# A change to a kernel

A Trainium2 kernel in Tile for eight cores. Each change is traced through the code before it is run; then its result is given, and at the end why.

## The inputs

From the reference program:

~~~python
kernel_name = 'mk_macaron_d1_jaxref_r2_50e679'
~~~

The reference program's inputs, by name, type and shape, before any split over the cores:

~~~text
L0_attn_x: bfloat16 [4, 4096, 512]
L0_attn_qkv_w: bfloat16 [1536, 512]
L0_attn_qkv_b: bfloat16 [1536]
L0_attn_rpb: bfloat16 [16, 25]
L0_attn_proj_w: bfloat16 [512, 512]
L0_attn_proj_b: bfloat16 [512]
L0_ffn_weight: bfloat16 [512, 512]
L0_ffn_bias: bfloat16 [512]
~~~

## The kernel

This version passes the check below.

~~~python
import concourse.bass as bass
from concourse import mybir
from concourse.libnrt import PhysicalAddress, get_dma_mask_from_physical, logical_to_physical_core_id
from concourse.masks import make_identity
A = mybir.AluOpType
F32 = mybir.dt.float32
BF = mybir.dt.bfloat16
I16 = mybir.dt.int16
ET = mybir.EngineType
ACT = mybir.ActivationFunctionType
AX = mybir.AxisListType.X
NTOK = 16384
OWN = 2048
HALO = 6
LOC = OWN + 2 * HALO
QH = 52
QP = 2 * QH
NB = 10
KPAD = 2092
QPAD = NB * 2 * QP
SCALE = 32 ** -0.5
EPS = 1e-5
def input_shard_spec():
    return {}
def kernel(tc, ins, outs):
    nc = tc.nc
    xin = ins["L0_attn_x"].rearrange("b l d -> (b l) d")
    wqkv, bqkv = ins["L0_attn_qkv_w"], ins["L0_attn_qkv_b"]
    rpb, wp, bp = ins["L0_attn_rpb"], ins["L0_attn_proj_w"], ins["L0_attn_proj_b"]
    wf, bf = ins["L0_ffn_weight"], ins["L0_ffn_bias"]
    out = outs[0].rearrange("b l d -> (b l) d")
    pid = nc.partition_id()
    import contextlib
    with contextlib.ExitStack() as es:
        ec = es.enter_context
        const = ec(tc.sbuf_pool(name="const", bufs=1))
        big = ec(tc.sbuf_pool(name="big", bufs=1))
        wk = ec(tc.sbuf_pool(name="wk", bufs=2))
        sm = ec(tc.sbuf_pool(name="sm", bufs=4))
        cp = ec(tc.sbuf_pool(name="cp", bufs=2))
        xld = ec(tc.sbuf_pool(name="xld", bufs=4))
        pmm = ec(tc.psum_pool(name="pmm", bufs=2))
        ptr = ec(tc.psum_pool(name="ptr", bufs=2))
        psS = ec(tc.psum_pool(name="psS", bufs=2))
        pso = ec(tc.psum_pool(name="pso", bufs=2))
        def perm_view(ap):
            return ap.rearrange("p (b j) -> p j b", b=16)
        def jb(ap):
            return ap.rearrange("p (j b) -> p j b", b=16)
        gath = nc.dram_tensor("gath", [7, 8, 256, 512], BF)
        wfn = cp.tile([128, 4, 512], BF, name="wn")
        for rt in range(4):
            nc.sync.dma_start(out=wfn[:, rt, :], in_=wf[:, :].rearrange("(b j) i -> j b i", j=32)[8 * rt:8 * rt + 8])
        xcur = {}
        def load_x(g):
            t = xld.tile([128, 2, 512], BF, name="xs")
            nc.sync.dma_start(out=t[:], in_=xin[bass.ds(pid * OWN + 256 * g, 256), :].rearrange("(t p) d -> p t d", p=128))
            xcur[g] = t
        load_x(0)
        xh = big.tile([12, 512], BF, name="xh")
        nc.sync.dma_start(out=xh[0:6, :], in_=xin[bass.ds((pid + 7) % 8 * OWN + (OWN - 6), 6), :])
        nc.sync.dma_start(out=xh[6:12, :], in_=xin[bass.ds((pid + 1) % 8 * OWN, 6), :])
        load_x(1)
        wqn = {}
        def load_wq(c):
            t = cp.tile([128, 4, 512], BF, name="wn")
            nc.scalar.dma_start(out=t[:], in_=wqkv[512 * c:512 * c + 512, :].rearrange("(t p) d -> p t d", p=128))
            wqn[c] = t
        load_wq(0)
        bq = const.tile([128, 12], BF, name="bq")
        nc.scalar.dma_start(out=bq[:], in_=bqkv[:].rearrange("(t p) -> p t", p=128))
        rp = const.tile([16, 25], BF, name="rp")
        nc.scalar.dma_start(out=rp[:], in_=rpb[:, :])
        brow = const.tile([128, 2, 512], BF, name="brow")
        nc.scalar.dma_start(out=brow[:, 0, :], in_=bf[:].unsqueeze(0).broadcast_to([128, 512]))
        nc.scalar.dma_start(out=brow[:, 1, :], in_=bp[:].unsqueeze(0).broadcast_to([128, 512]))
        ident = const.tile([128, 128], BF, name="ident")
        make_identity(nc, ident[:])
        mhalf = const.tile([128, 1], F32, name="mhalf")
        nc.vector.memset(mhalf[:], -0.5)
        bqf = const.tile([128, 12], F32, name="bqf")
        nc.vector.tensor_copy(bqf[:], bq[:])
        hb = const.tile([128, 512], BF, name="hb")
        nc.gpsimd.tensor_scalar(jb(hb[:]), perm_view(brow[:, 0, :]), 0.5, None, A.mult)
        xnT = big.tile([128, 4, KPAD], BF, name="xnT")
        QT = big.tile([128, 4, QPAD], BF, name="QT")
        KT = big.tile([128, 4, KPAD], BF, name="KT")
        aT = QT
        x1 = big.tile([128, 16, 512], BF, name="x1")
        x1h = big.tile([128, 512], BF, name="x1h")
        nc.gpsimd.memset(xnT[:, :, LOC:KPAD], 0.0)
        nc.gpsimd.memset(QT[:, :, OWN:QPAD], 0.0)
        nc.gpsimd.memset(KT[:, :, LOC:KPAD], 0.0)
        NV = 3
        vbuf = []
        for i in range(NV):
            vb = big.tile([128, 16, 33], BF, name=f"vb{i}")
            nc.gpsimd.memset(vb[:, :, 32:33], 1.0)
            vbuf.append(vb)
        NE = 6
        ebuf = []
        en = [0]
        for i in range(NE):
            eb = big.tile([128, 428], BF, name=f"eb{i}")
            nc.gpsimd.memset(eb[:, 416:428], 1.0)
            ebuf.append(eb)
        N = 128
        scr = [nc.dram_tensor(f"scr{k}", [16, 64, N], BF) for k in range(2)]
        er = const.tile([16, 2, N], BF, name="er")
        nc.vector.memset(er[:], 0.0)
        exr = const.tile([16, 25], BF, name="exr")
        nc.scalar.activation(exr[:], rp[:], ACT.Exp)
        rev = const.tile([16, 25], BF, name="rev")
        for idx in range(25):
            nc.gpsimd.tensor_copy(rev[:, 24 - idx:25 - idx], exr[:, idx:idx + 1])
        nc.gpsimd.tensor_copy(er[:, 0, 0:1], rev[:, 18:19])
        nc.gpsimd.tensor_copy(er[:, 0, N - 12:N], rev[:, 6:18])
        nc.gpsimd.tensor_copy(er[:, 1, 0:7], rev[:, 18:25])
        nc.gpsimd.tensor_copy(er[:, 1, N - 18:N], rev[:, 0:18])
        for k in range(2):
            nc.scalar.dma_start(out=scr[k][:, :, :], in_=er[:, k, :].unsqueeze(1).broadcast_to([16, 64, N]))
        tmid = big.tile([128, 4, 4, QH], BF, name="tmid")
        tfull = big.tile([128, 4, 4, 6], BF, name="tfull")
        tfirst = big.tile([128, 4, 4, QH], BF, name="tfirst")
        tlast = big.tile([128, 4, 4, QH], BF, name="tlast")
        def toep(s, i0, n, j):
            flat = s[:, :, :].rearrange("h a n -> h (a n)")
            v = flat[:, 0:64 * (N - 1)].rearrange("h (p m) -> p h m", m=N - 1)
            return v[:, :, i0:i0 + n].rearrange("p (r j) m -> p r j m", j=4)[:, :, j, :]
        for j in range(4):
            for half in range(2):
                nc.sync.dma_start(out=tmid[64 * half:64 * half + 64, j, :, :], in_=toep(scr[0], 0, QH, j))
                nc.sync.dma_start(out=tfull[64 * half:64 * half + 64, j, :, :], in_=toep(scr[1], 14 * half, 6, j))
        pm = const.tile([128, 1], F32, name="pm")
        nc.gpsimd.memset(pm[:], 1.0)
        def keep(p0, lo, hi):
            nc.gpsimd.affine_select(out=pm[p0:p0 + 64, :], in_=pm[p0:p0 + 64, :], pattern=[[0, 1]], compare_op=A.is_ge,
                                    fill=0.0, base=-lo, channel_multiplier=1)
            nc.gpsimd.affine_select(out=pm[p0:p0 + 64, :], in_=pm[p0:p0 + 64, :], pattern=[[0, 1]], compare_op=A.is_ge,
                                    fill=0.0, base=hi, channel_multiplier=-1)
        keep(0, 6, 18)
        keep(64, 13, 25)
        var = big.tile([128, 2, 16, 6], BF, name="var")
        nc.vector.tensor_scalar(var[:, 0, :, :], tfull[:].rearrange("p j r i -> p (j r) i"), pm[:, 0:1], None, A.mult)
        for half, i0 in ((0, 0), (1, 14)):
            nc.vector.tensor_copy(var[64 * half:64 * half + 64, 1, :, :],
                                  tmid[64 * half:64 * half + 64].rearrange("p j r i -> p (j r) i")[:, :, i0:i0 + 6])
        sel = big.tile([128, 16, 6], BF, name="sel")
        nc.sync.dma_start(out=sel[0:64, :, :], in_=var[0:64, bass.ds(pid % 2, 1), :, :].rearrange("p o c i -> p (o c) i"))
        nc.sync.dma_start(out=sel[64:128, :, :], in_=var[64:128, bass.ds((pid + 1) % 2, 1), :, :].rearrange("p o c i -> p (o c) i"))
        nc.gpsimd.tensor_copy(tfirst[:], tmid[:])
        nc.gpsimd.tensor_copy(tlast[:], tmid[:])
        nc.gpsimd.tensor_copy(tfirst[0:64].rearrange("p j r i -> p (j r) i")[:, :, 0:6], sel[0:64, :, :])
        nc.gpsimd.tensor_copy(tlast[64:128].rearrange("p j r i -> p (j r) i")[:, :, 14:20], sel[64:128, :, :])
        def quant(st, y, P, G, rstd=None, post=1.0):
            ab = wk.tile([128, 2, 512], BF, name=f"ab{st}")
            yv = y[0:P, 0:G, :]
            nc.vector.tensor_scalar(ab[0:P, 0:G, :].bitcast(I16), yv.bitcast(I16), 0x7fff, None, A.bitwise_and)
            yield
            t = wk.tile([128, 2, 256], BF, name=f"tree{st}")
            nc.vector.tensor_tensor(t[0:P, 0:G, :], ab[0:P, 0:G, 0:256], ab[0:P, 0:G, 256:512], A.max)
            n = 128
            while n >= 16:
                nc.vector.tensor_tensor(t[0:P, 0:G, 0:n], t[0:P, 0:G, 0:n], t[0:P, 0:G, n:2 * n], A.max)
                n //= 2
            yield
            am = t[0:P, 0:G, 0:16]
            a = sm.tile([128, 2, 16], F32, name="a")
            av = a[0:P, 0:G, :]
            nc.vector.tensor_scalar(av, am, 1.0 / 7.5, 1e-30, A.mult, A.max)
            rf = sm.tile([128, 2, 16], F32, name="rf")
            nc.vector.reciprocal(rf[0:P, 0:G, :], av)
            d = sm.tile([128, 2, 16], BF, name="d")
            nc.vector.tensor_copy(d[0:P, 0:G, :], rf[0:P, 0:G, :])
            sb = sm.tile([128, 2, 16], BF, name="sb")
            sbv = sb[0:P, 0:G, :]
            yield
            v = wk.tile([128, 2, 512], BF, name=f"v{st}")
            for g in range(G):
                nc.gpsimd.tensor_tensor(jb(v[0:P, g, :]), jb(y[0:P, g, :]),
                                        d[0:P, g, :].unsqueeze(1).broadcast_to([P, 32, 16]), A.mult)
            yield
            if rstd is not None:
                s = sm.tile([128, 2, 16], F32, name="s")
                nc.gpsimd.tensor_tensor(s[0:P, 0:G, :], am, rstd[0:P, 0:G].unsqueeze(2).broadcast_to([P, G, 16]), A.mult)
                nc.gpsimd.tensor_scalar(sbv, s[0:P, 0:G, :], 1e-30, None, A.max)
            else:
                nc.gpsimd.tensor_scalar(sbv, av, post, None, A.mult)
            vv = v[0:P, 0:G, :]
            Mv = ab[0:P, 0:G, :]
            nc.vector.tensor_scalar(Mv.bitcast(I16), vv.bitcast(I16), 0x7f80, 0x40, A.bitwise_and, A.bitwise_or)
            nc.vector.tensor_scalar(Mv, Mv, 1.5, 16.0, A.max, A.mult)
            yield
            nc.vector.tensor_tensor(vv, vv, Mv, A.add)
            nc.vector.tensor_tensor(vv, vv, Mv, A.subtract)
            yield
            xd = v
            for g in range(G):
                nc.vector.tensor_tensor(jb(xd[0:P, g, :]), jb(v[0:P, g, :]),
                                        sb[0:P, g, :].unsqueeze(1).broadcast_to([P, 32, 16]), A.mult)
            yield
            return xd
        def run(*gens):
            live = [g for g in gens if g is not None]
            while live:
                for g in list(live):
                    try:
                        next(g)
                    except StopIteration:
                        live.remove(g)
        wfT = const.tile([128, 4, 512], BF, name="wfT")
        wqT = const.tile([128, 4, 1536], BF, name="wqT")
        wpT = const.tile([128, 4, 512], BF, name="wpT")
        def prep_wf(g):
            y = wk.tile([128, 2, 512], BF, name="y0")
            for u in range(2):
                nc.scalar.copy(jb(y[:, u, :]), perm_view(wfn[:, 2 * g + u, :]))
            yield
            wd = yield from quant(0, y, 128, 2, None, post=0.5)
            for u in range(2):
                ps = ptr.tile([128, 4, 128], BF, name="tr")
                for k in range(4):
                    nc.tensor.transpose(ps[:, k, :], wd[:, u, 128 * k:128 * k + 128], ident[:])
                nc.scalar.copy(wfT[:, :, 128 * (2 * g + u):128 * (2 * g + u) + 128], ps[:])
                yield
        def prep_wq(c):
            if c:
                load_wq(c)
            for rt in range(4 * c, 4 * c + 4):
                src = wk.tile([128, 512], BF, name="wpm")
                (nc.gpsimd.tensor_copy if rt % 2 else nc.vector.tensor_copy)(jb(src[:]), perm_view(wqn[c][:, rt % 4, :]))
                ps = ptr.tile([128, 4, 128], BF, name="tr")
                for k in range(4):
                    nc.tensor.transpose(ps[:, k, :], src[:, 128 * k:128 * k + 128], ident[:])
                nc.scalar.copy(wqT[:, :, 128 * rt:128 * rt + 128], ps[:])
                yield
        bpe = const.tile([128, 512], BF, name="bpe")
        def prep_wp():
            wpn = cp.tile([128, 4, 512], BF, name="wn")
            for rt in range(4):
                nc.scalar.dma_start(out=wpn[:, rt, :], in_=wp[:, :].rearrange("(b j) i -> j b i", j=32)[8 * rt:8 * rt + 8])
            for rt in range(4):
                ps = ptr.tile([128, 4, 128], BF, name="tr")
                for k in range(4):
                    nc.tensor.transpose(ps[:, k, :], wpn[:, rt, 128 * k:128 * k + 128], ident[:])
                nc.scalar.copy(wpT[:, :, 128 * rt:128 * rt + 128], ps[:])
                yield
            bvb = wk.tile([128, 4, 128], BF, name="bvb")
            nc.gpsimd.tensor_copy(bvb[:], bq[:, 8:12].unsqueeze(2).broadcast_to([128, 4, 128]))
            ps = pmm.tile([128, 512], F32, name="mm")
            for k in range(4):
                nc.tensor.matmul(ps[:], lhsT=bvb[:, k, :], rhs=wpT[:, k, :], start=(k == 0), stop=(k == 3))
            nc.vector.tensor_tensor(jb(bpe[:]), jb(ps[:]), perm_view(brow[:, 1, :]), A.add)
            yield
        def rstd_from(vals, P, G, scale, eps):
            ve = sm.tile([128, 2], F32, name="ve")
            nc.gpsimd.tensor_scalar(ve[0:P, 0:G], vals, scale, eps, A.mult, A.add)
            rs = sm.tile([128, 2], F32, name="rs")
            nc.gpsimd.tensor_tensor(rs[0:P, 0:G], ve[0:P, 0:G], mhalf[0:P, 0:1].broadcast_to([P, G]), A.pow)
            return rs
        Q2 = 7.5 * 7.5
        def ffn_mm(st, xd, P, G):
            ps = ptr.tile([128, 4, 2, 128], BF, name="tr")
            for g in range(G):
                for k in range(4):
                    nc.tensor.transpose(ps[:, k, g, 0:P], xd[0:P, g, 128 * k:128 * k + 128], ident[0:P, 0:P])
            xT = wk.tile([128, 4, 2, 128], BF, name=f"xT{st}")
            nc.scalar.copy(xT[:, :, 0:G, 0:P], ps[:, :, 0:G, 0:P])
            yield
            for g in range(G):
                po = pmm.tile([128, 512], F32, name="mm")
                for k in range(4):
                    nc.tensor.matmul(po[0:P, :], lhsT=xT[:, k, g, 0:P], rhs=wfT[:, k, :], start=(k == 0), stop=(k == 3))
                yield g, po
        res = {}
        def A1(g):
            halo = g < 0
            P, G = (12, 1) if halo else (128, 2)
            def src(u):
                return xh[:, :] if halo else xcur[g][:, u, :]
            mv = sm.tile([128, 2, 2], F32, name="mv")
            y = wk.tile([128, 2, 512], BF, name="y0")
            nm = sm.tile([128, 2], F32, name="nm")
            for u in range(G):
                st = sm.tile([128, 6], F32, name="st")
                nc.vector.bn_stats(st[0:P, :], src(u))
                nc.vector.bn_aggr(mv[0:P, u, :], st[0:P, :])
            nc.vector.tensor_scalar(nm[0:P, 0:G], mv[0:P, 0:G, 0], -1.0, None, A.mult)
            yield
            for u in range(G):
                nc.scalar.activation(jb(y[0:P, u, :]), perm_view(src(u)), ACT.Identity, bias=nm[0:P, u:u + 1])
            rs = rstd_from(mv[0:P, 0:G, 1], P, G, Q2, Q2 * EPS)
            yield
            xd = yield from quant(0, y, P, G, rs)
            xb = wk.tile([128, 2, 512], BF, name="xb")
            for u in range(G):
                nc.gpsimd.tensor_tensor(jb(xb[0:P, u, :]), perm_view(src(u)), jb(hb[0:P, :]), A.add)
            res["A", g] = (xd, xb)
        def A2(g):
            halo = g < 0
            P, G = (12, 1) if halo else (128, 2)
            xd, xb = res.pop(("A", g))
            sums = sm.tile([128, 2], F32, name="sums")
            ssq = sm.tile([128, 2], F32, name="ssq")
            nm2 = sm.tile([128, 2], F32, name="nm2")
            dsts = [x1h[0:P, :]] if halo else [x1[:, 2 * g + u, :] for u in range(G)]
            for it in ffn_mm(0, xd, P, G):
                if it is None:
                    yield
                    continue
                u, po = it
                nc.vector.scalar_tensor_tensor(dsts[u], po[0:P, :], 1.0, xb[0:P, u, :], A.mult, A.add, accum_out=sums[0:P, u:u + 1])
                yield
            nc.vector.tensor_scalar(nm2[0:P, 0:G], sums[0:P, 0:G], -1.0 / 512, None, A.mult)
            for u in range(G):
                jk = wk.tile([128, 512], BF, name="jk")
                nc.scalar.activation(jk[0:P, :], dsts[u], ACT.Square, bias=nm2[0:P, u:u + 1], accum_out=ssq[0:P, u:u + 1])
            yield
            rs2 = rstd_from(ssq[0:P, 0:G], P, G, 1.0 / 512, EPS)
            yield
            xn = wk.tile([128, 2, 512], BF, name="xn")
            for u in range(G):
                nc.vector.tensor_scalar(xn[0:P, u, :], dsts[u], nm2[0:P, u:u + 1], rs2[0:P, u:u + 1], A.add, A.mult)
            yield
            ps = ptr.tile([128, 4, 2, 128], BF, name="tr")
            for u in range(G):
                for k in range(4):
                    nc.tensor.transpose(ps[:, k, u, 0:P], xn[0:P, u, 128 * k:128 * k + 128], ident[0:P, 0:P])
            if halo:
                nc.scalar.copy(xnT[:, :, 0:6], ps[:, :, 0, 0:6])
                nc.scalar.copy(xnT[:, :, OWN + 6:OWN + 12], ps[:, :, 0, 6:12])
            else:
                c = 6 + 256 * g
                nc.scalar.copy(xnT[:, :, c:c + 256], ps[:].rearrange("p k u t -> p k (u t)"))
                for u in range(G):
                    nc.gpsimd.tensor_tensor(dsts[u], dsts[u], bpe[:], A.add)
            yield
        def B(g):
            c0, n = 6 + 256 * g, 256
            for r2 in range(2):
                ps = pmm.tile([128, 2, 256], F32, name="mm")
                for rr in range(2):
                    r = 2 * r2 + rr
                    for k in range(4):
                        nc.tensor.matmul(ps[:, rr, :], lhsT=wqT[:, k, 128 * r:128 * r + 128], rhs=xnT[:, k, c0:c0 + n],
                                         start=(k == 0), stop=(k == 3))
                for rr in range(2):
                    r = 2 * r2 + rr
                    nc.scalar.activation(QT[:, r, c0 - 6:c0 - 6 + n], ps[:, rr, :], ACT.Identity, bias=bqf[:, r:r + 1])
                yield
                ps = pmm.tile([128, 2, 256], F32, name="mm")
                for rr in range(2):
                    r = 4 + 2 * r2 + rr
                    for k in range(4):
                        nc.tensor.matmul(ps[:, rr, :], lhsT=wqT[:, k, 128 * r:128 * r + 128], rhs=xnT[:, k, c0:c0 + n],
                                         start=(k == 0), stop=(k == 3))
                nc.scalar.copy(KT[:, 2 * r2:2 * r2 + 2, c0:c0 + n], ps[:])
                yield
        def Bhalo():
            ps = pmm.tile([128, 4, 2, 6], F32, name="mm")
            for r in range(4):
                for e, c0 in enumerate((0, OWN + 6)):
                    for k in range(4):
                        nc.tensor.matmul(ps[:, r, e, :], lhsT=wqT[:, k, 512 + 128 * r:512 + 128 * r + 128],
                                         rhs=xnT[:, k, c0:c0 + 6], start=(k == 0), stop=(k == 3))
            for e, c0 in enumerate((0, OWN + 6)):
                nc.scalar.copy(KT[:, :, c0:c0 + 6], ps[:, :, e, :])
            yield
        def C(b):
            Es = []
            vbs = []
            for pr in range(2):
                q0 = QP * (2 * b + pr)
                vb = vbuf[(2 * b + pr) % NV]
                ps = pmm.tile([128, 512], F32, name="mm")
                for k in range(4):
                    for half in range(2):
                        s0 = q0 + QH * half
                        nc.tensor.matmul(ps[64 * half:64 * half + 64, :], lhsT=xnT[:, k, s0:s0 + 64],
                                         rhs=wqT[:, k, 1024:1536], start=(k == 0), stop=(k == 3))
                nc.scalar.copy(vb[:, :, 0:32], ps[:].rearrange("p (h d) -> p h d", h=16))
                vbs.append(vb)
                yield
            for jp in range(2):
                sp = [psS.tile([128, 2, 4, QH], F32, name="S") for _ in range(2)]
                for pr in range(2):
                    for r in range(4):
                        for half in range(2):
                            s0 = QP * (2 * b + pr) + QH * half
                            for jj in range(2):
                                j = 2 * jp + jj
                                nc.tensor.matmul(sp[jj][64 * half:64 * half + 64, pr, r, :],
                                                 lhsT=KT[32 * j:32 * j + 32, r, s0:s0 + 64],
                                                 rhs=QT[32 * j:32 * j + 32, r, s0:s0 + QH], start=True, stop=True)
                yield
                for jj in range(2):
                    j = 2 * jp + jj
                    Ef = ebuf[en[0] % NE]
                    en[0] += 1
                    E = Ef[:, 0:416].rearrange("p (a r q) -> p a r q", a=2, r=4)
                    nc.scalar.activation(E, sp[jj][:], ACT.Exp, scale=SCALE)
                    if b in (0, NB - 1):
                        for pr in range(2):
                            tab = tfirst if (b == 0 and pr == 0) else (tlast if (b == NB - 1 and pr == 1) else tmid)
                            nc.vector.tensor_tensor(E[:, pr], E[:, pr], tab[:, j], A.mult)
                    else:
                        nc.vector.tensor_tensor(E, E, tmid[:, j].unsqueeze(1).broadcast_to([128, 2, 4, QH]), A.mult)
                    Es.append(Ef)
                    yield
            for pr in range(2):
                q0 = QP * (2 * b + pr)
                at = wk.tile([128, 16, 32], BF, name="at")
                for hf in range(2):
                    po = pso.tile([128, 8, 33], F32, name="po")
                    for hh in range(8):
                        h = 8 * hf + hh
                        j, r = h % 4, h // 4
                        for half in range(2):
                            e0 = QH * (4 * pr + r)
                            nc.tensor.matmul(po[64 * half:64 * half + 64, hh, :], lhsT=Es[j][64 * half:64 * half + 64, e0:e0 + 64],
                                             rhs=vbs[pr][64 * half:64 * half + 64, h, :], start=True, stop=True)
                    rc = sm.tile([128, 8], F32, name="rc")
                    nc.vector.reciprocal(rc[:], po[:, :, 32])
                    nc.vector.tensor_tensor(at[:, 8 * hf:8 * hf + 8, :], po[:, :, 0:32],
                                            rc[:].unsqueeze(2).broadcast_to([128, 8, 32]), A.mult)
                    yield
                ps2 = ptr.tile([128, 4, 128], BF, name="tr")
                for k in range(4):
                    nc.tensor.transpose(ps2[:, k, :], at[:, 4 * k:4 * k + 4, :].rearrange("p h d -> p (h d)"), ident[:])
                for half in range(2):
                    nc.scalar.copy(aT[:, :, q0 + QH * half:q0 + QH * half + QH], ps2[:, :, 64 * half:64 * half + QH])
                yield
        def D1(t2):
            G = 2
            sums = sm.tile([128, 2], F32, name="sums")
            ssq = sm.tile([128, 2], F32, name="ssq")
            nm2 = sm.tile([128, 2], F32, name="nm2")
            x2 = wk.tile([128, 2, 512], BF, name="x2")
            y = wk.tile([128, 2, 512], BF, name="y1")
            for g in range(G):
                t = 2 * t2 + g
                ps = pmm.tile([128, 512], F32, name="mm")
                for k in range(4):
                    nc.tensor.matmul(ps[:], lhsT=aT[:, k, 128 * t:128 * t + 128], rhs=wpT[:, k, :], start=(k == 0), stop=(k == 3))
                nc.vector.scalar_tensor_tensor(x2[:, g, :], ps[:], 1.0, x1[:, t, :], A.mult, A.add, accum_out=sums[:, g:g + 1])
                yield
            nc.vector.tensor_scalar(nm2[:, 0:G], sums[:, 0:G], -1.0 / 512, None, A.mult)
            for g in range(G):
                nc.vector.tensor_scalar(y[:, g, :], x2[:, g, :], nm2[:, g:g + 1], None, A.add)
                jk = wk.tile([128, 512], BF, name="jk")
                nc.scalar.activation(jk[:], x2[:, g, :], ACT.Square, bias=nm2[:, g:g + 1], accum_out=ssq[:, g:g + 1])
            yield
            rs = rstd_from(ssq[:, 0:G], 128, G, Q2 / 512, Q2 * EPS)
            xd = yield from quant(1, y, 128, G, rs)
            for g in range(G):
                nc.gpsimd.tensor_tensor(x2[:, g, :], x2[:, g, :], hb[:], A.add)
            res["D", t2] = (xd, x2)
        def D2(t2):
            xd, x2 = res.pop(("D", t2))
            mine = cp.tile([128, 2, 512], BF, name="mine")
            for it in ffn_mm(1, xd, 128, 2):
                if it is None:
                    yield
                    continue
                g, po = it
                nc.vector.tensor_tensor(mine[:, g, :].rearrange("p (b j) -> p j b", b=16), jb(po[:]), jb(x2[:, g, :]), A.add)
                yield
            to_rank0(t2, mine)
            yield
        def to_rank0(c, mine):
            for arm in tc.SwitchCoreId([ET.Pool, ET.SP]):
                rank, base = arm.logical % 8, arm.logical - arm.logical % 8
                pas = [PhysicalAddress.from_phys(logical_to_physical_core_id(base + r, arm.node_id_4), node_id=arm.node_id_4)
                       for r in range(8)]
                masks = [get_dma_mask_from_physical(p.phys, pas[0].phys) for p in pas]
                if rank:
                    cc.remote_dma(gath[rank - 1, c].rearrange("(t p) d -> p t d", p=128), mine[:], remote_sem=cc.sems[c],
                                  pid=pas[0].pnc, routing_id=pas[0].rid, dma_engine_mask=masks[rank])
                else:
                    if c == 0:
                        cc.wait_entry_barrier(synchronizes=[gath[:, :, :, :]])
                    nc.sync.dma_start(out=out[256 * c:256 * c + 256, :].rearrange("(t p) d -> p t d", p=128), in_=mine[:])
                    cc.wait_inc(cc.sems[c], sum(m.bit_count() for m in masks[1:]), acquire=[gath[:, :, :, :]])
                    for r in range(7):
                        nc.sync.dma_start(out=out[OWN * (r + 1) + 256 * c:OWN * (r + 1) + 256 * c + 256, :], in_=gath[r, c])
        def chain(*gens):
            for g in gens:
                yield from g
        run(prep_wf(0))
        run(prep_wf(1), prep_wq(0))
        run(A1(-1), prep_wq(1))
        run(A1(0), prep_wq(2))
        run(A2(-1))
        run(prep_wp())
        bwin = {0: [0], 1: [1], 2: [2], 3: [3], 4: [4, 5], 5: [6], 6: [7], 7: [8, 9]}
        cc = ec(tc.collective(replica_groups=[list(range(8))], shared_outs=[gath[:, :, :, :]], sems=8))
        for s in range(1, 13):
            if s + 1 < 8:
                load_x(s + 1)
            gens = []
            if 0 <= s - 6 < 8:
                gens.append(D2(s - 6))
            if 0 <= s - 5 < 8:
                gens.append(D1(s - 5))
            if 0 <= s - 3 < 8:
                gens.append(chain(*[C(b) for b in bwin[s - 3]]))
            if s == 2:
                run(Bhalo())
            if 0 <= s - 2 < 8:
                gens.append(B(s - 2))
            if 0 <= s - 1 < 8:
                gens.append(A2(s - 1))
            if s < 8:
                gens.append(A1(s))
            run(*gens)
        run(D2(7))
~~~

## The check

Each version is built for the chip and then run in the instruction-level simulator with its race detector on. The run must end, and the outputs must be finite and agree with the reference within bounds. A version can fail by a data race, a semaphore race, a deadlock, NaN or inf, wrong values, a read of memory that it has not written, or a refusal by the build. The simulator fills memory that was never written with NaN and refuses most reads of bytes that still belong to an earlier tile. Tile gives a tile its slot at its first write; tiles of one tag take their slots in the order in which the code first writes them, while other ready work may be reordered; a deadlock over slots is found when the kernel is built. The race detector takes semaphore waits and drains, with what follows from them, as order. Queue order serves between TensorE's matmuls and transposes, except in the row-tile case below; on another engine it does not order a compute instruction's write after an earlier compute instruction's read, whatever the distance. It also counts as data races, when nothing orders them, two engines on one PSUM bank and 32-partition quadrant, reads included; two matmuls from different row tiles of one tiling mode into one bank and quadrant; and two Pool instructions in which different Q7 cores both read or both write the same 16 partitions, the cores being counted from each operand's start partition. A wait on an engine's compute instruction covers its earlier compute instructions. Most reads of SBUF or PSUM bytes last written under another tensor's name are refused, padding included.

## Change 1, to the kernel above

~~~diff
--- before.py
+++ after.py
@@ -36,7 +36,8 @@
         const = ec(tc.sbuf_pool(name="const", bufs=1))
         big = ec(tc.sbuf_pool(name="big", bufs=1))
         wk = ec(tc.sbuf_pool(name="wk", bufs=2))
-        sm = ec(tc.sbuf_pool(name="sm", bufs=4))
+        wa = ec(tc.sbuf_pool(name="wa", bufs=3))
+        sm = ec(tc.sbuf_pool(name="sm", bufs=6))
         cp = ec(tc.sbuf_pool(name="cp", bufs=2))
         xld = ec(tc.sbuf_pool(name="xld", bufs=4))
         pmm = ec(tc.psum_pool(name="pmm", bufs=2))
@@ -61,6 +62,7 @@
         nc.sync.dma_start(out=xh[0:6, :], in_=xin[bass.ds((pid + 7) % 8 * OWN + (OWN - 6), 6), :])
         nc.sync.dma_start(out=xh[6:12, :], in_=xin[bass.ds((pid + 1) % 8 * OWN, 6), :])
         load_x(1)
+        load_x(2)
         wqn = {}
         def load_wq(c):
             t = cp.tile([128, 4, 512], BF, name="wn")
@@ -81,7 +83,6 @@
         bqf = const.tile([128, 12], F32, name="bqf")
         nc.vector.tensor_copy(bqf[:], bq[:])
         hb = const.tile([128, 512], BF, name="hb")
-        nc.gpsimd.tensor_scalar(jb(hb[:]), perm_view(brow[:, 0, :]), 0.5, None, A.mult)
         xnT = big.tile([128, 4, KPAD], BF, name="xnT")
         QT = big.tile([128, 4, QPAD], BF, name="QT")
         KT = big.tile([128, 4, KPAD], BF, name="KT")
@@ -104,67 +105,63 @@
             eb = big.tile([128, 428], BF, name=f"eb{i}")
             nc.gpsimd.memset(eb[:, 416:428], 1.0)
             ebuf.append(eb)
-        N = 128
-        scr = [nc.dram_tensor(f"scr{k}", [16, 64, N], BF) for k in range(2)]
-        er = const.tile([16, 2, N], BF, name="er")
-        nc.vector.memset(er[:], 0.0)
-        exr = const.tile([16, 25], BF, name="exr")
-        nc.scalar.activation(exr[:], rp[:], ACT.Exp)
-        rev = const.tile([16, 25], BF, name="rev")
-        for idx in range(25):
-            nc.gpsimd.tensor_copy(rev[:, 24 - idx:25 - idx], exr[:, idx:idx + 1])
-        nc.gpsimd.tensor_copy(er[:, 0, 0:1], rev[:, 18:19])
-        nc.gpsimd.tensor_copy(er[:, 0, N - 12:N], rev[:, 6:18])
-        nc.gpsimd.tensor_copy(er[:, 1, 0:7], rev[:, 18:25])
-        nc.gpsimd.tensor_copy(er[:, 1, N - 18:N], rev[:, 0:18])
-        for k in range(2):
-            nc.scalar.dma_start(out=scr[k][:, :, :], in_=er[:, k, :].unsqueeze(1).broadcast_to([16, 64, N]))
         tmid = big.tile([128, 4, 4, QH], BF, name="tmid")
         tfull = big.tile([128, 4, 4, 6], BF, name="tfull")
         tfirst = big.tile([128, 4, 4, QH], BF, name="tfirst")
         tlast = big.tile([128, 4, 4, QH], BF, name="tlast")
-        def toep(s, i0, n, j):
-            flat = s[:, :, :].rearrange("h a n -> h (a n)")
-            v = flat[:, 0:64 * (N - 1)].rearrange("h (p m) -> p h m", m=N - 1)
-            return v[:, :, i0:i0 + n].rearrange("p (r j) m -> p r j m", j=4)[:, :, j, :]
-        for j in range(4):
-            for half in range(2):
-                nc.sync.dma_start(out=tmid[64 * half:64 * half + 64, j, :, :], in_=toep(scr[0], 0, QH, j))
-                nc.sync.dma_start(out=tfull[64 * half:64 * half + 64, j, :, :], in_=toep(scr[1], 14 * half, 6, j))
-        pm = const.tile([128, 1], F32, name="pm")
-        nc.gpsimd.memset(pm[:], 1.0)
-        def keep(p0, lo, hi):
-            nc.gpsimd.affine_select(out=pm[p0:p0 + 64, :], in_=pm[p0:p0 + 64, :], pattern=[[0, 1]], compare_op=A.is_ge,
-                                    fill=0.0, base=-lo, channel_multiplier=1)
-            nc.gpsimd.affine_select(out=pm[p0:p0 + 64, :], in_=pm[p0:p0 + 64, :], pattern=[[0, 1]], compare_op=A.is_ge,
-                                    fill=0.0, base=hi, channel_multiplier=-1)
-        keep(0, 6, 18)
-        keep(64, 13, 25)
-        var = big.tile([128, 2, 16, 6], BF, name="var")
-        nc.vector.tensor_scalar(var[:, 0, :, :], tfull[:].rearrange("p j r i -> p (j r) i"), pm[:, 0:1], None, A.mult)
-        for half, i0 in ((0, 0), (1, 14)):
-            nc.vector.tensor_copy(var[64 * half:64 * half + 64, 1, :, :],
-                                  tmid[64 * half:64 * half + 64].rearrange("p j r i -> p (j r) i")[:, :, i0:i0 + 6])
-        sel = big.tile([128, 16, 6], BF, name="sel")
-        nc.sync.dma_start(out=sel[0:64, :, :], in_=var[0:64, bass.ds(pid % 2, 1), :, :].rearrange("p o c i -> p (o c) i"))
-        nc.sync.dma_start(out=sel[64:128, :, :], in_=var[64:128, bass.ds((pid + 1) % 2, 1), :, :].rearrange("p o c i -> p (o c) i"))
-        nc.gpsimd.tensor_copy(tfirst[:], tmid[:])
-        nc.gpsimd.tensor_copy(tlast[:], tmid[:])
-        nc.gpsimd.tensor_copy(tfirst[0:64].rearrange("p j r i -> p (j r) i")[:, :, 0:6], sel[0:64, :, :])
-        nc.gpsimd.tensor_copy(tlast[64:128].rearrange("p j r i -> p (j r) i")[:, :, 14:20], sel[64:128, :, :])
-        def quant(st, y, P, G, rstd=None, post=1.0):
-            ab = wk.tile([128, 2, 512], BF, name=f"ab{st}")
+        def tables():
+            N = 128
+            scr = [nc.dram_tensor(f"scr{k}", [16, 64, N], BF) for k in range(2)]
+            er = const.tile([16, 2, N], BF, name="er")
+            nc.vector.memset(er[:], 0.0)
+            exr = const.tile([16, 25], BF, name="exr")
+            nc.scalar.activation(exr[:], rp[:], ACT.Exp)
+            rev = const.tile([16, 25], BF, name="rev")
+            for idx in range(25):
+                nc.gpsimd.tensor_copy(rev[:, 24 - idx:25 - idx], exr[:, idx:idx + 1])
+            nc.gpsimd.tensor_copy(er[:, 0, 0:1], rev[:, 18:19])
+            nc.gpsimd.tensor_copy(er[:, 0, N - 12:N], rev[:, 6:18])
+            nc.gpsimd.tensor_copy(er[:, 1, 0:7], rev[:, 18:25])
+            nc.gpsimd.tensor_copy(er[:, 1, N - 18:N], rev[:, 0:18])
+            for k in range(2):
+                nc.scalar.dma_start(out=scr[k][:, :, :], in_=er[:, k, :].unsqueeze(1).broadcast_to([16, 64, N]))
+            def toep(s, i0, n, j):
+                flat = s[:, :, :].rearrange("h a n -> h (a n)")
+                v = flat[:, 0:64 * (N - 1)].rearrange("h (p m) -> p h m", m=N - 1)
+                return v[:, :, i0:i0 + n].rearrange("p (r j) m -> p r j m", j=4)[:, :, j, :]
+            for j in range(4):
+                for half in range(2):
+                    nc.sync.dma_start(out=tmid[64 * half:64 * half + 64, j, :, :], in_=toep(scr[0], 0, QH, j))
+                    nc.sync.dma_start(out=tfull[64 * half:64 * half + 64, j, :, :], in_=toep(scr[1], 14 * half, 6, j))
+            pm = const.tile([128, 1], F32, name="pm")
+            nc.gpsimd.memset(pm[:], 1.0)
+            def keep(p0, lo, hi):
+                nc.gpsimd.affine_select(out=pm[p0:p0 + 64, :], in_=pm[p0:p0 + 64, :], pattern=[[0, 1]], compare_op=A.is_ge,
+                                        fill=0.0, base=-lo, channel_multiplier=1)
+                nc.gpsimd.affine_select(out=pm[p0:p0 + 64, :], in_=pm[p0:p0 + 64, :], pattern=[[0, 1]], compare_op=A.is_ge,
+                                        fill=0.0, base=hi, channel_multiplier=-1)
+            keep(0, 6, 18)
+            keep(64, 13, 25)
+            var = big.tile([128, 2, 16, 6], BF, name="var")
+            nc.vector.tensor_scalar(var[:, 0, :, :], tfull[:].rearrange("p j r i -> p (j r) i"), pm[:, 0:1], None, A.mult)
+            for half, i0 in ((0, 0), (1, 14)):
+                nc.vector.tensor_copy(var[64 * half:64 * half + 64, 1, :, :],
+                                      tmid[64 * half:64 * half + 64].rearrange("p j r i -> p (j r) i")[:, :, i0:i0 + 6])
+            sel = big.tile([128, 16, 6], BF, name="sel")
+            nc.sync.dma_start(out=sel[0:64, :, :], in_=var[0:64, bass.ds(pid % 2, 1), :, :].rearrange("p o c i -> p (o c) i"))
+            nc.sync.dma_start(out=sel[64:128, :, :], in_=var[64:128, bass.ds((pid + 1) % 2, 1), :, :].rearrange("p o c i -> p (o c) i"))
+            nc.gpsimd.tensor_copy(tfirst[:], tmid[:])
+            nc.gpsimd.tensor_copy(tlast[:], tmid[:])
+            nc.gpsimd.tensor_copy(tfirst[0:64].rearrange("p j r i -> p (j r) i")[:, :, 0:6], sel[0:64, :, :])
+            nc.gpsimd.tensor_copy(tlast[64:128].rearrange("p j r i -> p (j r) i")[:, :, 14:20], sel[64:128, :, :])
+        def quant(st, y, P, G, rstd=None, post=1.0, veng=None):
+            veng = veng or nc.gpsimd
+            ab = (wk if st else wa).tile([128, 2, 512], BF, name=f"ab{st}")
             yv = y[0:P, 0:G, :]
-            nc.vector.tensor_scalar(ab[0:P, 0:G, :].bitcast(I16), yv.bitcast(I16), 0x7fff, None, A.bitwise_and)
-            yield
-            t = wk.tile([128, 2, 256], BF, name=f"tree{st}")
-            nc.vector.tensor_tensor(t[0:P, 0:G, :], ab[0:P, 0:G, 0:256], ab[0:P, 0:G, 256:512], A.max)
-            n = 128
-            while n >= 16:
-                nc.vector.tensor_tensor(t[0:P, 0:G, 0:n], t[0:P, 0:G, 0:n], t[0:P, 0:G, n:2 * n], A.max)
-                n //= 2
-            yield
-            am = t[0:P, 0:G, 0:16]
+            amt = sm.tile([128, 2, 16], F32, name="am")
+            am = amt[0:P, 0:G, :]
+            nc.vector.tensor_reduce(am, yv.rearrange("p g (j b) -> p g b j", b=16), AX, A.max, apply_absolute_value=True)
+            yield
             a = sm.tile([128, 2, 16], F32, name="a")
             av = a[0:P, 0:G, :]
             nc.vector.tensor_scalar(av, am, 1.0 / 7.5, 1e-30, A.mult, A.max)
@@ -175,9 +172,9 @@
             sb = sm.tile([128, 2, 16], BF, name="sb")
             sbv = sb[0:P, 0:G, :]
             yield
-            v = wk.tile([128, 2, 512], BF, name=f"v{st}")
-            for g in range(G):
-                nc.gpsimd.tensor_tensor(jb(v[0:P, g, :]), jb(y[0:P, g, :]),
+            v = wa.tile([128, 2, 512], BF, name=f"v{st}")
+            for g in range(G):
+                veng.tensor_tensor(jb(v[0:P, g, :]), jb(y[0:P, g, :]),
                                         d[0:P, g, :].unsqueeze(1).broadcast_to([P, 32, 16]), A.mult)
             yield
             if rstd is not None:
@@ -212,11 +209,11 @@
         wqT = const.tile([128, 4, 1536], BF, name="wqT")
         wpT = const.tile([128, 4, 512], BF, name="wpT")
         def prep_wf(g):
-            y = wk.tile([128, 2, 512], BF, name="y0")
+            y = wk.tile([128, 2, 512], BF, name="y1")
             for u in range(2):
                 nc.scalar.copy(jb(y[:, u, :]), perm_view(wfn[:, 2 * g + u, :]))
             yield
-            wd = yield from quant(0, y, 128, 2, None, post=0.5)
+            wd = yield from quant(1, y, 128, 2, None, post=0.5, veng=nc.gpsimd if g else nc.vector)
             for u in range(2):
                 ps = ptr.tile([128, 4, 128], BF, name="tr")
                 for k in range(4):
@@ -228,7 +225,7 @@
                 load_wq(c)
             for rt in range(4 * c, 4 * c + 4):
                 src = wk.tile([128, 512], BF, name="wpm")
-                (nc.gpsimd.tensor_copy if rt % 2 else nc.vector.tensor_copy)(jb(src[:]), perm_view(wqn[c][:, rt % 4, :]))
+                nc.scalar.copy(jb(src[:]), perm_view(wqn[c][:, rt % 4, :]))
                 ps = ptr.tile([128, 4, 128], BF, name="tr")
                 for k in range(4):
                     nc.tensor.transpose(ps[:, k, :], src[:, 128 * k:128 * k + 128], ident[:])
@@ -273,13 +270,13 @@
                     nc.tensor.matmul(po[0:P, :], lhsT=xT[:, k, g, 0:P], rhs=wfT[:, k, :], start=(k == 0), stop=(k == 3))
                 yield g, po
         res = {}
-        def A1(g):
+        def A1(g, veng=None):
             halo = g < 0
             P, G = (12, 1) if halo else (128, 2)
             def src(u):
                 return xh[:, :] if halo else xcur[g][:, u, :]
             mv = sm.tile([128, 2, 2], F32, name="mv")
-            y = wk.tile([128, 2, 512], BF, name="y0")
+            y = wa.tile([128, 2, 512], BF, name="y0")
             nm = sm.tile([128, 2], F32, name="nm")
             for u in range(G):
                 st = sm.tile([128, 6], F32, name="st")
@@ -291,8 +288,8 @@
                 nc.scalar.activation(jb(y[0:P, u, :]), perm_view(src(u)), ACT.Identity, bias=nm[0:P, u:u + 1])
             rs = rstd_from(mv[0:P, 0:G, 1], P, G, Q2, Q2 * EPS)
             yield
-            xd = yield from quant(0, y, P, G, rs)
-            xb = wk.tile([128, 2, 512], BF, name="xb")
+            xd = yield from quant(0, y, P, G, rs, veng=veng)
+            xb = wa.tile([128, 2, 512], BF, name="xb")
             for u in range(G):
                 nc.gpsimd.tensor_tensor(jb(xb[0:P, u, :]), perm_view(src(u)), jb(hb[0:P, :]), A.add)
             res["A", g] = (xd, xb)
@@ -430,12 +427,12 @@
                 for half in range(2):
                     nc.scalar.copy(aT[:, :, q0 + QH * half:q0 + QH * half + QH], ps2[:, :, 64 * half:64 * half + QH])
                 yield
-        def D1(t2):
+        def D1(t2, veng=None):
             G = 2
             sums = sm.tile([128, 2], F32, name="sums")
             ssq = sm.tile([128, 2], F32, name="ssq")
             nm2 = sm.tile([128, 2], F32, name="nm2")
-            x2 = wk.tile([128, 2, 512], BF, name="x2")
+            x2 = wa.tile([128, 2, 512], BF, name="x2")
             y = wk.tile([128, 2, 512], BF, name="y1")
             for g in range(G):
                 t = 2 * t2 + g
@@ -451,7 +448,7 @@
                 nc.scalar.activation(jk[:], x2[:, g, :], ACT.Square, bias=nm2[:, g:g + 1], accum_out=ssq[:, g:g + 1])
             yield
             rs = rstd_from(ssq[:, 0:G], 128, G, Q2 / 512, Q2 * EPS)
-            xd = yield from quant(1, y, 128, G, rs)
+            xd = yield from quant(1, y, 128, G, rs, veng=veng)
             for g in range(G):
                 nc.gpsimd.tensor_tensor(x2[:, g, :], x2[:, g, :], hb[:], A.add)
             res["D", t2] = (xd, x2)
@@ -486,31 +483,34 @@
         def chain(*gens):
             for g in gens:
                 yield from g
-        run(prep_wf(0))
-        run(prep_wf(1), prep_wq(0))
-        run(A1(-1), prep_wq(1))
-        run(A1(0), prep_wq(2))
+        run(prep_wf(0), prep_wf(1), A1(0, nc.vector), prep_wq(0))
+        nc.gpsimd.tensor_scalar(jb(hb[:]), perm_view(brow[:, 0, :]), 0.5, None, A.mult)
+        run(A1(1), A1(-1), prep_wq(1), prep_wq(2))
+        tables()
+        run(A2(0), A1(2), prep_wp())
         run(A2(-1))
-        run(prep_wp())
         bwin = {0: [0], 1: [1], 2: [2], 3: [3], 4: [4, 5], 5: [6], 6: [7], 7: [8, 9]}
         cc = ec(tc.collective(replica_groups=[list(range(8))], shared_outs=[gath[:, :, :, :]], sems=8))
-        for s in range(1, 13):
+        for s in range(2, 13):
             if s + 1 < 8:
                 load_x(s + 1)
             gens = []
-            if 0 <= s - 6 < 8:
+            if s == 12:
+                gens += [D2(6), D2(7)]
+            elif s >= 6:
                 gens.append(D2(s - 6))
-            if 0 <= s - 5 < 8:
+            if s == 11:
+                gens += [D1(6, nc.vector), D1(7)]
+            elif 5 <= s < 11:
                 gens.append(D1(s - 5))
-            if 0 <= s - 3 < 8:
+            if 3 <= s < 11:
                 gens.append(chain(*[C(b) for b in bwin[s - 3]]))
             if s == 2:
                 run(Bhalo())
-            if 0 <= s - 2 < 8:
+            if s < 10:
                 gens.append(B(s - 2))
-            if 0 <= s - 1 < 8:
+            if s < 9:
                 gens.append(A2(s - 1))
-            if s < 8:
-                gens.append(A1(s))
+            if s < 7:
+                gens.append(A1(s + 1))
             run(*gens)
-        run(D2(7))
~~~

### Trace

1. The diff in order.
   - Pools: new `wa` pool with bufs=3, and `sm` goes from 4 to 6. A third early load, `load_x(2)`, takes one of 4 `xs` slots.
   - The `hb` write (`nc.gpsimd.tensor_scalar(jb(hb[:]), ...)`) is removed from the prologue.
   - The table code moves into `tables()`.
   - `quant`: the abs-and-max tree becomes one `tensor_reduce` into the F32 tag `am`. `ab0` and all `v` tiles move to `wa`, and `veng` picks the engine for `v`.
   - `prep_wf` uses tags `y1`, `ab1` and `v1`. `prep_wq` copies on ScalarE.
   - `A1`: `y0` and `xb` move to `wa`. `D1`: `x2` moves to `wa`. Both take `veng`.
   - Driver: new prologue runs, with the `hb` write placed after the first. The loop starts at s=2, A1 is one step further ahead, and D1(6), D1(7) and D2(6), D2(7) are paired.

2. `xs` slots. Loads 0, 1 and 2 come in the prologue, and s=2 loads 3, giving four slots. Load 4 at s=3 takes slot 0, whose last reader is A1(0)'s `xb` add in the prologue. A1(s+1) runs for s=2..6, that is groups 3..7, each loaded at the top of the same s. The last load is 7 at s=6. Closed.

3. `wn` slots (cp, 2). The order is wfn, wq0, wq1, wq2, wpn. `load_wq(1)` waits for wfn's readers in `prep_wf`, and `load_wq(2)` for wq0's readers; both sets come in the first run. wpn waits for `prep_wq(1)`, which ends in the second run. No cycle.

4. The new reduce. `yv.rearrange("p g (j b) -> p g b j", b=16)` has shape [P, G, 16, 32]. Reducing the last axis gives [P, G, 16], which matches `am`. The old tree halved 512 columns to 16, pairing columns with equal index mod 16, which is the same grouping b. A max rounds nothing, and absolute value replaces the 0x7fff mask. `am` is SBUF F32 and then feeds VectorE and GpSimd operations, and no PSUM operand appears. `ab` lost its first write, so who writes it now? `tensor_scalar(Mv.bitcast(I16), vv.bitcast(I16), 0x7f80, 0x40, ...)` writes the same [0:P, 0:G] before `Mv` is read. Closed.

5. Slots of `v0` and `xb` (3 each). First writes of `v0` come from A1(0), then A1(1) and A1(-1), then A1(2). The fourth takes A1(0)'s slot, whose last reader is A2(0)'s transpose block. A2(0) stands first in `run(A2(0), A1(2), prep_wp())`, so its transposes are issued in round 1, before A1(2) reaches its `v`. A2(0)'s `xb` reads are in rounds 2 and 3, while A1(2) writes `xb` in its last round. At s=2, A1(3) needs a slot while A1(1) is consumed by A2(1), and A1(-1) has been consumed by `run(A2(-1))`. Each release depends only on earlier work.

6. Does A2(0) read `bpe` before `prep_wp` writes it, now that both share a run? A2(0) yields at the `xT` copy (1), u=0 (2), u=1 (3), the squares (4), `rs2` (5) and `xn` (6). The `bpe[:]` adds come in round 7. `prep_wp` yields four times for rt, then writes `bpe` in round 5, so the write precedes the read in code order and Tile draws the dependency. `wfT` is complete after run 1. Closed by the count.

7. The tail. At s=11, D2(5) reads `x2` of group 5 while D1(6) and D1(7) write two more: three live tiles in three slots. `y1` has two tiles in two slots. `v1` holds groups 5, 6 and 7, which fits three. At s=12, D2(6) and D2(7) allocate two `mine` tiles from cp with 2 buffers, and each goes through its own `to_rank0(c, mine)` with `cc.sems[c]`. D2 covers 0..5 for s=6..11, then 6 and 7. C covers s=3..10, B s=2..9 and A2 s=2..8 for groups 1..7. All groups appear once.

8. The tables. `tables()` is called before the loop, and `tmid`, `tfirst` and `tlast` are first read in C(0) at s=3. `rp` is loaded in the prologue. The closure finds `const`, `big` and `nc`. Closed.

9. The moved `hb` write. Who reads `hb`, and is the first read after the write? Readers are A1's last lines, `nc.gpsimd.tensor_tensor(jb(xb[0:P, u, :]), perm_view(src(u)), jb(hb[0:P, :]), A.add)`, and D1's `x2` add. The first driver line is `run(prep_wf(0), prep_wf(1), A1(0, nc.vector), prep_wq(0))`. `run` drives each generator until `StopIteration`, so A1(0) reaches its end inside this call: after `xd = yield from quant(...)` it executes the `xb` loop for u=0 and u=1 and then stores `res["A", 0]`.

10. The only write of `hb` is `nc.gpsimd.tensor_scalar(jb(hb[:]), ...)` on the line after that `run`. Could the scheduler lift it above the reads? Dependencies come from tracing order, so a write traced after a read is a write-after-read, which holds the write behind the read. Does anything else fill `hb`? It is a bufs=1 const tile with its own name, and the prologue keeps only the allocation `hb = const.tile([128, 512], BF, name="hb")`. The remaining `hb[` uses are reads. So A1(0)'s two `xb` adds read all 128 partitions of a tile with no earlier write.

11. Effect. The bytes of `hb` at that time were never written under its name. The simulator fills such memory with NaN, and `xb` of group 0 would carry it into `x1`, had the read itself not been flagged. A1(1) and A1(-1) come after the write and are sound.

12. Weighing. Slots, tails, `bpe` order and the reduce hold. The fault in `hb` is certain on every schedule and lies in the first run, before any output. The forecast is a read of memory never written. A less likely form is a build-time stop, because the tile has no slot at that read, or NaN reported downstream.

Verdict before the run: it reads memory that it has not written, or goes out of bounds (chance of passing: 3 in 100).

### Result

The version read memory that it had not written, or went out of bounds.

~~~text
concourse.bass_interp.WorkerFailure: Worker process crashed during simulation: 1 (exit code 1), 2 (exit code 1), 3 (exit code 1), 4 (exit code 1), 5 (exit code 1), 6 (exit code 1), 7 (exit code 1), 8 (exit code 1)
Worker 1 raised RuntimeError: Attempt to read data for sbuf tensor hb_166 (id: 18) accessed memory that's uninitialized
(The other workers' errors are in this exception's `raised`, and on stderr.)
~~~

## Trying a fix

Steps 9 to 11 already found this fault. The uninitialized tensor `hb_166` is `hb`, and the RuntimeError quoted from worker 1 fits A1(0)'s `xb` adds. Directly before `run(prep_wf(0), prep_wf(1), A1(0, nc.vector), prep_wq(0))`, the only write covers every reader.

~~~diff
--- before.py
+++ after.py
@@ -484,6 +484,6 @@
             for g in gens:
                 yield from g
+        nc.gpsimd.tensor_scalar(jb(hb[:]), perm_view(brow[:, 0, :]), 0.5, None, A.mult)
         run(prep_wf(0), prep_wf(1), A1(0, nc.vector), prep_wq(0))
-        nc.gpsimd.tensor_scalar(jb(hb[:]), perm_view(brow[:, 0, :]), 0.5, None, A.mult)
         run(A1(1), A1(-1), prep_wq(1), prep_wq(2))
         tables()
~~~

The write of all 512 columns on 128 partitions is now traced before any reader, so each `xb` and `x2` add depends on it. Its source `brow[:, 0, :]` is loaded in the prologue. No tile, slot or byte is added. The slot orders of `v0`, `xb`, `x2` and `wn` hold on recount, and `bpe` is written before its reads. The remaining risk is a later race or wrong value that the early stop hid. Chance of passing: 88 in 100.

The patched version passed the check.

The run confirms that the `hb` write traced ahead of the first `run` ends the stop, and that no further fault hid behind it under this check; the patched version was not run on a chip. The patch cures the fault. It gives up only the place that change 1 chose for that write, after the first `run`, and keeps the rest. The write's old line in the prologue would serve as well.

## Why change 1 failed

The rule comes from the check's own statement: for most reads, a tile must be written under its name before the read. `run` exhausts its generators, so everything in them is traced ahead of the next driver line, and a write traced later can only become a write-after-read. Before the change, the write in the prologue stood ahead of every `run`.

A chip would be harmed too (not run): the code gives those bytes no value, so leftover SBUF contents would enter `xb` of group 0, then `x1`, and through `xnT` the attention.

The trace in hindsight. The forecast was right, by the right cause. Steps 9 and 10 decided it, and they hold. Recounted against the code: four `xs` slots with loads 3 to 7 at s=2 to 6, the seven rounds of A2(0) against `prep_wp`'s `bpe` write in round 5, three live `x2` tiles at s=11, and the `v0` order. These hold. One sentence of step 8 is false: of the three tables only `tfirst` is first read in C(0) at s=3. `tmid` is first read inside `tables()` itself, by the copies into `var`, `tfirst` and `tlast`, and `tlast` is read only in C(9) at s=10. Every one of these reads still follows its write, so the closing of step 8 stands. The result settles step 12's doubt: the build went through and the simulator stopped at the read, so neither a build stop nor a downstream NaN came first. The patched version keeps the pools, tables and loop of change 1, which fits the closings of steps 2 to 8 under this check.

To carry over. When a change moves a constant's only write later in the driver, list every read of it and check whether a generator run to its end before that line already reaches one, down to the generator's last lines.
